# A change to a kernel

A Trainium2 kernel in raw Bass. Each change is traced through the code before it is run; then its result is given, and at the end why.

## The inputs

The reference program's inputs, by name, type and shape:

~~~text
x: float32 [4, 128, 512]
ctx_768: float32 [4, 2048, 384]
mask_BxS_bf1: bool [4, 128]
mask_BxS2_bf1: bool [4, 2048]
L0_xattn_Wq: float32 [512, 128]
L0_xattn_Wk: float32 [384, 128]
L0_xattn_Wv: float32 [384, 512]
L0_xattn_W_film_in: float32 [512, 1024]
L0_xattn_b_film_in: float32 [1024]
L0_xattn_W_film_out: float32 [512, 1024]
L0_xattn_b_film_out: float32 [1024]
L0_xattn_g_norm_in: float32 [512]
L0_xattn_b_norm_in: float32 [512]
L0_xattn_g_norm_out: float32 [512]
L0_xattn_b_norm_out: float32 [512]
L0_xattn_g_ffn: float32 [512]
L0_xattn_b_ffn: float32 [512]
L0_xattn_W1: float32 [512, 2048]
L0_xattn_b1: float32 [2048]
L0_xattn_W2: float32 [2048, 512]
L0_xattn_b2: float32 [512]
L0_xattn_log_dt: float32 [512]
L0_xattn_A_re: float32 [512, 64]
L0_xattn_A_im: float32 [512, 64]
L0_xattn_C_re: float32 [512, 64]
L0_xattn_C_im: float32 [512, 64]
L0_xattn_D_skip: float32 [512]
L0_xattn_mod_gate: float32 []
L0_attn_Wq: float32 [512, 512]
L0_attn_Wk: float32 [512, 512]
L0_attn_Wv: float32 [512, 512]
L0_attn_Wo: float32 [512, 512]
L0_ffn_gate_w: float32 [16, 512]
L0_ffn_w1: float32 [16, 512, 1024]
L0_ffn_w2: float32 [16, 1024, 512]
~~~

## The kernel

This version passes the check below. Parts that the changes do not touch are left out, as marked.

~~~python
import math
from contextlib import ExitStack
import numpy as np
import concourse.bass as bass
from concourse import mybir
P = 128
B, T, D = 4, 128, 512
G, DV = 2048, 384
XH, DH = 4, 32
TOPK = 32
NCH = 32
NST = 64
HID = 4 * D
NH = 16
E, F, CAP = 16, 1024, 80
KD = D // P
KV = DV // P
GC, GT = G // 512, G // P
NT = B * XH
LA, LB = 8, 16
SCALE = 1.0 / math.sqrt(DH)
EPS = 1e-5
MASKED = -1.0e30
TAKEN = -3.0e38
ROUND = float(1.5 * 2 ** 23)
TWO_PI = 6.283185
NSLOT = E * CAP
NROW = NSLOT + 2 * B * T
NXC = NSLOT // P
NPAIR, ROWS, TAIL = E // 2, 64, CAP - 64
FIRST = 2 * CAP + TAIL
XCH = [1] + [min((2 * CAP * (m + 1) + TAIL - 1) // P + 1, NXC) for m in range(1, NPAIR)] + [NXC]
GRP = [3 + 3 * m + XCH[m] - XCH[0] for m in range(NPAIR + 1)]
UP = [max(2 * m - 1, 0) for m in range(NPAIR)]
DOWN = [min(2 * m + 2, 2 * NPAIR - 1) for m in range(NPAIR)]
NPH, NSC = NT // 2, 5
VECS = ("b2", "g_out", "b_out")
PROJ = [("v", 0), ("v", 1), ("v", 2), ("q", 0), ("k", 0), ("v", 3)] + [(a, u) for u in range(1, 4) for a in "qk"]
PROJ_BANK = [6, 7, 6, 7, 6, 7, 6, 7, 6, 7, 6, 7]
CONST = {}
# ... lines 41 to 46 left out
NCONST = _at
NEAR = CONST["fxa"][0]
def shape_constants():
    c = np.zeros((P, NCONST), np.float32)
    def put(name, a):
        at, w = CONST[name]
        c[:, at:at + w] = a
# ... lines 54 to 85 left out
def sums_until(i):
    return 3 * (i // XH) + max(i % XH, 1)
def build(nc, I, out, xrows, yrows, kdram):
    fp32, bf16, u32, u8 = mybir.dt.float32, mybir.dt.bfloat16, mybir.dt.uint32, mybir.dt.uint8
    ALU, ACT, AX = mybir.AluOpType, mybir.ActivationFunctionType, mybir.AxisListType
    ctx = ExitStack()
    with ctx:
        def sb(name, shape, dt=fp32):
            return ctx.enter_context(nc.sbuf_tensor(name, shape, dt))
        class Sems(dict):
            def __missing__(self, name):
                self[name] = ctx.enter_context(nc.semaphore(name))
                return self[name]
        S_ = Sems()
        X = sb("X", [P, B, D])
        XT = sb("XT", [P, B, D])
        TT = sb("TT", [P, KD, D])
        QT = sb("QT", [P, B * T])
        CST = sb("CST", [P, NCONST])
        KA = sb("KA", [P, D])
        KP = sb("KP", [P, D])
        KB = sb("KB", [P, D])
        WQ = sb("WQ", [P, KD, P])
        WK = sb("WK", [P, KV, P])
        CCT = sb("CCT", [P, KV, B * T])
        CC = sb("CC", [P, DV])
        MU8 = sb("MU8", [P, G], u8)
        MROW = sb("MROW", [P, G], bf16)
        ONEB = sb("ONEB", [P, P], bf16)
        V32 = sb("V32", [P, 4, TOPK])
        FL = sb("FL", [P, 4])
        FQ = sb("FQ", [32, 4])
        SELB = sb("SELB", [P, B], bf16)
        FT = sb("FT", [32, 32])
        FTT = sb("FTT", [32, 32])
        FM = sb("FM", [1, 1], u32)
        EV = sb("EV", [P, TOPK])
        SM = sb("SM", [P, 4, 4])
        BN = sb("BN", [P, B, 6])
        MV = sb("MV", [P, B, 2])
        VE = sb("VE", [P, B])
        RS = sb("RS", [P, B])
        TM8 = sb("TM8", [P, B], u8)
        TM = sb("TM", [P, B])
        MG = sb("MG", [P, 1])
        DSK = sb("DSK", [P, KD])
        B1 = sb("B1", [P, HID // P])
        GFF = sb("GFF", [P, KD])
        BFF = sb("BFF", [P, KD])
# ... lines 135 to 138 left out
        PR = sb("PR", [P, B, E])
# ... lines 140 to 142 left out
        OH = sb("OH", [P, B, 2, E])
        PICK = sb("PICK", [P, B, E], bf16)
        TRIB = sb("TRIB", [P, P], bf16)
        RT = sb("RT", [P, B, E])
        RF = sb("RF", [P, B, E])
        R2 = sb("R2", [P, B, 2])
        SL = sb("SL", [P, B, 2])
        SLU = sb("SLU", [P, B, 2], u32)
        WT2 = sb("WT2", [P, B, 2])
        WS = sb("WS", [P, B, 4])
        EV3 = sb("EV3", [P, 1])
        GWT = sb("GWT", [P, KD, E])
        SCU = sb("SCU", [P, B, 2], u32)
        SC2 = sb("SC2", [P, B, 2])
        OKW = sb("OKW", [P, B, 2])
        LW = sb("LW", [P, B, 2])
        LS = sb("LS", [P, B, 2])
        IDB = sb("IDB", [P, P], bf16)
        CMB = sb("CMB", [P, P], bf16)
        WM = sb("WM", [P, 4, B])
        AR_W = 37888
        AR = sb("AR", [P, AR_W])
        def at(off, *shape):
            n = int(np.prod(shape))
            assert off + n <= AR_W
            v = AR[:, off:off + n]
            if len(shape) == 2:
                v = v.rearrange("p (a b) -> p a b", b=shape[1])
            elif len(shape) == 3:
                v = v.rearrange("p (a b c) -> p a b c", b=shape[1], c=shape[2])
            return v
        CTX = at(0, GT, DV)
        CXT = [at(6144, KV, 512), at(7680, KV, 512), at(0, KV, 512), at(1536, KV, 512)]
        KT = [at(9216, G), at(11264, G)]
        SC = [at(13312 + 2048 * n, G) for n in range(NSC)]
        W = [at(23552, G), X[:, :, :].rearrange("p b d -> p (b d)")]
        DS = TT[:, :, :].rearrange("p k d -> p (k d)")
        AT = at(25600, GT, P)
        XW = at(25600, G)
        ABC = at(25600, 4, D)
        SA = [at(31744 + 512 * n, D) for n in range(4)] + [CCT[:, n, :] for n in range(3)] \
            + [TT[:, n, :] for n in range(3)] + [at(31744 + 512 * n, D) for n in range(2)]
        ZT = at(27648, LB, P)
        MGN = at(29696, LB, P)
        PM = at(31744, P, LA)
        PW = at(32768, P, LA)
        AL, UT, A1, A2 = (at(33792 + 512 * n, D) for n in range(4))
        ZA = at(35840, P, LA)
        MA = at(36864, P, LA)
        KRAW = QT[:, :].rearrange("p (a b) -> p a b", b=P)
        KTD, DTE, RDEN = KA, KA, KP
        CAND = [KA[:, n * 256:(n + 1) * 256].rearrange("p (a b) -> p a b", b=8) for n in range(2)]
        RD = KP[:, :].rearrange("p (a b) -> p a b", b=LB)
        GRPS = P // 16
        GD = KB[:, :]
        WV = at(11264, KV, D)
        WFI = [at(6144 + 2 * D * k, 2 * D) for k in range(KD)]
        WFO = [at(o, 2 * D) for o in (19456, 20480, 13312, 14336)]
        G_IN, B_IN = at(10240, D), at(10752, D)
        BFI, BFO = at(29696, 2, D), at(30720, 2, D)
        CTT, XL = at(15360, KD, B * T), at(17408, B, D)
        U, US = [at(35840 + 512 * n, D) for n in range(4)], at(35328, D)
        GEL = at(0, HID // P, B * T)
        VEC = {n: at(11264 + 512 * k, D) for k, n in enumerate(VECS)}
        W1 = at(21504, KD, HID)
        W2 = at(29696, HID // P, D)
        WTR = at(21504, 4, KD, D)
        QA, KS, VA = at(29696, KD, B * T), at(31744, KD, B * T), at(33792, B, D)
        PB = at(35840, 4, B * T)
        PBT = at(13824, 4, B * T)
        ARC, AO = at(9728, B * T), at(19456, KD, B * T)
        ZRO = at(5632, D)
        XG = at(15872, NXC, D)
        XET = at(8192, KD, NSLOT + TAIL)
        EW = [at(0, 2, KD * F), at(29696, 2, KD * F), at(21504, 2, KD * F)]
        EW1 = [w.rearrange("p a (k n) -> p a k n", k=KD) for w in EW]
        EW2 = [w.rearrange("p a (k n) -> p a k n", k=F // P) for w in EW]
        GA = at(15872, B, 2, D)
        H, HTL = CCT[:, 0:2, :].rearrange("p a b -> p (a b)"), CCT[:, 2, :]
        HT = TT[:, 0:2, :].rearrange("p a (b c) -> p (a b) c", c=P)
        HTT = TT[:, 2, :].rearrange("p (a b) -> p a b", b=P)
        YT = [TT[:, 3, 0:256], TT[:, 3, 256:512]]
        Y = [XT[:, 0, :], XT[:, 1, :]]
        OWM, OWT = XT[:, 2, :], [XT[:, 3, :], KA[:, :]]
        OHF = at(13824, B, FIRST)
        OHM = KP[:, :].rearrange("p (a b) -> p a b", b=P)
        OHT = [v[:, :].rearrange("p (a b) -> p a b", b=P) for v in (KB, QT)]
        def c(name, rows=P):
            o, w = CONST[name]
            return CST[0:rows, o:o + w]
        ident = c("ident")
        PS = ctx.enter_context(nc.psum_tensor("PS", [P, 8, 512], fp32))
        block = ctx.enter_context(nc.Block())
        class Chain:
            def __init__(self, eng, name):
                self.eng, self.sem, self.n = eng, S_[name], 0
            def __call__(self, ins):
                self.n += 1
                ins.then_inc(self.sem, 1)
                self.eng.wait_ge(self.sem, self.n)
        @block.sync
        def _(eng):
            def load(dst, src, sem):
                eng.dma_start(dst, src).then_inc(S_[sem], 16)
            ctxv = I["ctx"].rearrange("b (j p) d -> b p j d", p=P)
            cxtv = I["ctxT"].rearrange("b (j p) g -> b p j g", p=P)
            def load_ctxT(n):
                b, k = divmod(n, GC)
                load(CXT[n if n < 4 else n % 2], cxtv[b, :, :, k * 512:k * 512 + 512],
                     f"ld_cxt{n if n < 4 else n % 2}")
            def load_ctx(b):
                for k in range(GC):
                    load(CTX[:, 4 * k:4 * k + 4, :], ctxv[b, :, 4 * k:4 * k + 4, :], f"ld_ctx{k}")
# ... lines 256 to 333 left out
            def load_half(s):
                for x in range(2):
                    if s in UP:
                        load(EW1[s % 3][:, x, :, :], w1v[2 * UP.index(s) + x], f"ld_e{s % 3}")
                    else:
                        load(EW2[s % 3][:, x, :, :], w2v[2 * DOWN.index(s) + x], f"ld_e{s % 3}")
# ... lines 340 to 348 left out
            for h in range(NXC // 2):
                lo = max(2 * h, 1)
                load(XG[:, lo:2 * h + 2, :], xgv[:, lo:2 * h + 2, :], f"ld_xg{h}")
            for s in range(3, 2 * NPAIR):
                if s - 3 in UP:
                    eng.wait_ge(S_["m1_ps"], UP.index(s - 3) + 1)
                else:
                    eng.wait_ge(S_["m2_ps"], DOWN.index(s - 3) + 1)
                load_half(s)
            for b in range(B):
# ... lines 359 to 362 left out
        def _(eng):
            link = Chain(eng, "pool_chain")
            def rstd(n, lo=0, hi=B):
                eng.wait_ge(S_["var"], n)
                eng.tensor_tensor(RS[:, lo:hi], VE[:, lo:hi], c("mhalf")[:, lo:hi], ALU.pow).then_inc(S_["rstd"], 1)
            def add_head(i):
# ... lines 369 to 372 left out
                if h == 1:
                    if b:
                        eng.wait_ge(S_["at_ps"], 4 * b)
                    else:
                        eng.wait_ge(S_["q_ps"], 2)
                    for half in (slice(0, G // 2), slice(G // 2, G)):
                        last = eng.tensor_tensor(DS[:, half], W[0][:, half], W[1][:, half], ALU.add)
                    last.then_inc(S_["added"], 1)
                else:
                    eng.wait_ge(S_["added"], sums_until(i) - 1)
                    for half in (slice(0, G // 2), slice(G // 2, G)):
                        last = eng.tensor_tensor(DS[:, half], DS[:, half], W[i % 2][:, half], ALU.add)
                    last.then_inc(S_["added"], 1)
            def fractions(q):
                eng.wait_ge(S_["whole"], q + 1)
                eng.tensor_tensor(ZA, ZA, MA, ALU.subtract).then_inc(S_["frac"], 1)
                for half in (slice(0, LB // 2), slice(LB // 2, LB)):
                    last = eng.tensor_tensor(ZT[:, half, :], ZT[:, half, :], MGN[:, half, :], ALU.subtract)
                last.then_inc(S_["frac"], 1)
            def magnitudes(q):
                eng.wait_ge(S_["trig"], 2 * q + 1)
                eng.tensor_tensor(PM, ZA, MA, ALU.mult).then_inc(S_["pm"], 1)
                eng.wait_ge(S_["pm"], q + 1)
                for lo, hi in ((0, NST), (NST, 0)):
                    eng.dma_start(PW[hi:hi + NST], PM[lo:lo + NST]).then_inc(S_["swap"], 16)
                eng.wait_ge(S_["trig"], 2 * q + 2)
                eng.tensor_tensor(ZT[:, 0:LB // 2, :], ZT[:, 0:LB // 2, :], MGN[:, 0:LB // 2, :], ALU.mult)
                eng.tensor_tensor(ZT[:, LB // 2:LB, :], ZT[:, LB // 2:LB, :], MGN[:, LB // 2:LB, :], ALU.mult)\
                   .then_inc(S_["steps"], 1)
            def powers(q):
                eng.wait_ge(S_["swap"], 32 * (q + 1))
                a1, a2 = (v[:, q * P:(q + 1) * P].unsqueeze(2).broadcast_to([P, P, LA]) for v in (A1, A2))
                link(eng.tensor_tensor(PM, PM, a1, ALU.mult))
                link(eng.tensor_tensor(PW, PW, a2, ALU.mult))
                eng.tensor_tensor(PM, PM, PW, ALU.subtract).then_inc(S_["powers"], 1)
            def gains(b):
                eng.wait_ge(S_["xn"], b + 1)
                link(eng.tensor_tensor(XL[:, b, :], XL[:, b, :], G_IN, ALU.mult))
                eng.tensor_tensor(XL[:, b, :], XL[:, b, :], B_IN, ALU.add).then_inc(S_["xlg"], 1)
# ... lines 412 to 482 left out
                rstd(8 + 2 * b, b, b + 1)
                rstd(9 + 2 * b, b, b + 1)
            for b in range(B):
                rstd(16 + b, b, b + 1)
            eng.wait_ge(S_["st_zero"], 16)
            eng.wait_ge(S_["slots"], 1)
            for b in range(B):
                for k in range(2):
                    eng.indirect_dma_start(xrows, bass.IndirectOffsetOnAxis(ap=SCU[:, b, k:k + 1], axis=0),
                                           XL[:, b, :], None).then_inc(S_["st_x"], 16)
            eng.wait_ge(S_["gslots"], 1)
            eng.wait_ge(S_["xg_ps"], NXC - 1)
            eng.wait_ge(S_["st_y0"], 16 * 6 * (NPAIR // 2))
            eng.wait_ge(S_["st_y1"], 16 * 6 * (NPAIR // 2 - 1))
            for b in range(B):
                for k in range(2):
                    eng.indirect_dma_start(GA[:, b, k, :], None, yrows, bass.IndirectOffsetOnAxis(
                        ap=SLU[:, b, k:k + 1], axis=0)).then_inc(S_[f"ld_g{b}"], 16)
        @block.scalar
        def _(eng):
            link = Chain(eng, "act_chain")
            def columns(b, bank, ps, done):
                eng.wait_ge(S_[ps], b + 1)
                eng.activation(TT[:, :, b * T:(b + 1) * T], PS[:, bank, :].rearrange("p (a b) -> p a b", b=T),
                               ACT.Copy).then_inc(S_[done], 1)
            def context_keys(b, chunks):
                for k in chunks:
                    n = GC * b + k
                    eng.wait_ge(S_["kt_ps"], n + 1)
                    if k == 0 and b >= 2:
                        eng.wait_ge(S_["s_ps"], 2 * GC * (b - 1))
                    eng.activation(KT[b % 2][:, k * 512:(k + 1) * 512], PS[:, 4 + n % 2, :], ACT.Copy)\
                       .then_inc(S_["kt_sb"], 1)
            def scores(m, chunks):
                for k in chunks:
                    n = GC * m + k
                    eng.wait_ge(S_["s_ps"], n + 1)
                    for j in range(2):
                        i = 2 * m + j
                        if k == 0 and i >= NSC:
                            eng.wait_ge(S_["masked"], i - NSC + 1)
                        eng.activation(SC[i % NSC][:, k * 512:(k + 1) * 512], PS[:, 2 * (k % 2) + j, :], ACT.Copy)\
                           .then_inc(S_["s_sb"], 1)
            def exponentials(m):
                eng.wait_ge(S_["topk"], m + 1)
                pair = [(i, V32[:, i % 4, :], SM[:, i % 4, :]) for i in (2 * m, 2 * m + 1)]
                for i, v, a in pair:
                    link(eng.activation(a[:, 0:1], v[:, 0:1], ACT.Copy, scale=-SCALE))
                for i, v, a in pair:
                    link(eng.activation(EV[:, :], v, ACT.Exp, bias=a[:, 0:1], scale=SCALE, accum_out=a[:, 1:2]))
# ... lines 533 to 541 left out
            def attended_rows(b, part):
                for k in part:
                    eng.wait_ge(S_["at_ps"], 4 * b + k + 1)
                    if b and k == 0:
                        eng.wait_ge(S_["cc_ps"], b)
                    eng.activation(AT[:, 4 * k:4 * k + 4, :], PS[:, 5 + k % 2, :]
                                   .rearrange("p (a b) -> p a b", b=P), ACT.Copy).then_inc(S_["at_sb"], 1)
            def attended(b):
                eng.wait_ge(S_["cc_ps"], b + 1)
                eng.activation(CC[:, :], PS[:, 6, 0:DV], ACT.Copy, scale=TM[:, b:b + 1]).then_inc(S_["cc_sb"], 1)
                eng.wait_ge(S_["cct_ps"], b + 1)
                eng.activation(CCT[:, :, b * T:(b + 1) * T], PS[:, 6, 0:DV].rearrange("p (a b) -> p a b", b=P),
                               ACT.Copy).then_inc(S_["cct_sb"], 1)
            def lag_turns(q):
                ut = UT[:, q * P:(q + 1) * P]
                if q:
                    eng.wait_ge(S_["g_ps"], q)
                for k in range(LA):
                    eng.activation(ZA[:, :, k], ut, ACT.Identity, bias=c("off1"), scale=float(LB * k))
            def step_turns(q):
                ut = UT[:, q * P:(q + 1) * P]
                for k in range(LB):
                    last = eng.activation(ZT[:, k, :], ut, ACT.Identity, bias=c("off1"), scale=float(k))
                last.then_inc(S_["turn"], 1)
            def powers(q):
                al = AL[:, q * P:(q + 1) * P]
                eng.wait_ge(S_["frac"], 2 * q + 2)
                link(eng.activation(ZA, ZA, ACT.Sin, scale=TWO_PI))
                link(eng.activation(ZT, ZT, ACT.Sin, scale=TWO_PI))
                eng.preload_act_table_set("natural_log_exp_and_others")
                for k in range(LA):
                    last = eng.activation(MA[:, :, k], al, ACT.Exp, scale=float(LB * k))
                last.then_inc(S_["trig"], 1)
                for k in range(LB):
                    last = eng.activation(MGN[:, k, :], al, ACT.Exp, scale=float(k))
                last.then_inc(S_["trig"], 1)
            def text_columns(b, bank):
                eng.wait_ge(S_["tr_ps"], b + 1)
                eng.activation(TT[:, :, b * T:(b + 1) * T], PS[:, bank, :].rearrange("p (a b) -> p a b", b=T),
                               ACT.Copy).then_inc(S_["tr_sb"], 1)
            eng.wait_ge(S_["ld_x"], 16)
            eng.dma_start(DTE[:, :], I["log_dt"].partition_broadcast(P)).then_inc(S_["ld_dt"], 16)
# ... lines 584 to 591 left out
            eng.wait_ge(S_["q_ps"], 1)
            eng.activation(QT[:, 0:T], PS[:, 6, 0:T], ACT.Copy).then_inc(S_["q_sb"], 1)
            eng.wait_ge(S_["ut"], 1)
            lag_turns(0)
# ... lines 596 to 606 left out
            for m in range(NPH + 1):
# ... lines 608 to 628 left out
                else:
# ... lines 630 to 636 left out
                    if m == 0:
                        for b in range(1, B):
                            text_columns(b, (5, 7)[b % 2])
                        eng.wait_ge(S_["q_ps"], 2)
                        eng.activation(QT[:, T:B * T], PS[:, 6, T:B * T], ACT.Copy).then_inc(S_["q_sb"], 1)
                    if m == 2:
                        eng.wait_ge(S_["ld_small"], 16 * 7)
                        link(eng.activation(TM[:, :], TM8[:, :], ACT.Copy))
                    if 2 <= q < 4:
                        attended(q - 2)
# ... lines 647 to 650 left out
            for k in range(KD):
                eng.wait_ge(S_["ct_ps"], k + 1)
                eng.activation(CTT[:, k, 0:3 * T], PS[:, k, 0:3 * T], ACT.Copy, scale=MG[:, 0:1])\
                   .then_inc(S_["ct_sb"], 1)
            eng.wait_ge(S_["ld_bf"], 32)
            for v in (BFI, BFO):
                eng.activation(v[:, 0, :], v[:, 0, :], ACT.Identity, bias=c("one"), scale=MG[:, 0:1])\
                   .then_inc(S_["gate"], 1)
                eng.activation(v[:, 1, :], v[:, 1, :], ACT.Copy, scale=MG[:, 0:1]).then_inc(S_["gate"], 1)
            attended_rows(3, range(4))
            attended(3)
            eng.wait_ge(S_["kt2_ps"], 1)
            eng.activation(KTD[:, :], PS[:, 5, :], ACT.Copy).then_inc(S_["ktd"], 1)
            eng.wait_ge(S_["ct_ps"], KD + 1)
            eng.activation(CTT[:, :, 3 * T:B * T], PS[:, 0, :].rearrange("p (a b) -> p a b", b=T),
                           ACT.Copy, scale=MG[:, 0:1]).then_inc(S_["ct_sb"], 1)
            eng.wait_ge(S_["spec_ps"], 1)
            for dst, bank in ((KA, 4), (KP, 5), (KB, 7)):
                eng.activation(dst[:, :], PS[:, bank, :], ACT.Copy).then_inc(S_["spec"], 1)
            def ffn_columns(b):
                eng.wait_ge(S_["th_ps"], b + 1)
                for k in range(KD):
                    last = eng.activation(TT[:, k, b * T:(b + 1) * T], PS[:, 5, k * P:(k + 1) * P], ACT.Identity,
                                          bias=BFF[:, k:k + 1], scale=GFF[:, k:k + 1])
                last.then_inc(S_["th_sb"], 1)
# ... lines 676 to 684 left out
            def projected(n):
                a, u = PROJ[n]
                dst = {"q": QA, "k": KS, "v": VA}[a]
                eng.wait_ge(S_["qkv_ps"], n + 1)
                eng.activation(dst[:, u, :], PS[:, PROJ_BANK[n], :], ACT.Copy).then_inc(S_["qkv_sb"], 1)
            def exponents(u):
                for j in range(4):
                    eng.wait_ge(S_["a_shift"], 4 * u + j + 1)
                    eng.activation(PB[:, j, :], PB[:, j, :], ACT.Exp, scale=SCALE).then_inc(S_["a_exp"], 1)
            def row_reciprocals(u):
                eng.wait_ge(S_["av_ps"], u + 1)
                if u:
                    eng.wait_ge(S_["ao_sb"], u)
                link(eng.activation(ARC, PS[:, 7, :], ACT.Ln))
                eng.activation(ARC, ARC, ACT.Exp, scale=-1.0).then_inc(S_["a_rec"], 1)
            def weights(u, part):
                for j in part:
                    eng.wait_ge(S_["pt_ps"], 4 * u + j + 1)
                    if u and j == 0:
                        eng.wait_ge(S_["av_ps"], u)
                    eng.activation(PBT[:, j, :], PS[:, 4 + j % 2, :], ACT.Copy).then_inc(S_["pt_sb"], 1)
            for n in range(3):
                projected(n)
# ... lines 708 to 733 left out
            for j in range(2):
                eng.wait_ge(S_["first_ps"], j + 1)
                eng.activation(XET[:, 2 * j:2 * j + 2, 0:FIRST], PS[:, j, 0:2 * FIRST]
                               .rearrange("p (a b) -> p a b", b=FIRST), ACT.Copy).then_inc(S_["first_sb"], 1)
            def pair_gelu(m):
                eng.wait_ge(S_["m1_ps"], m + 1)
                if m:
                    eng.wait_ge(S_["ht_ps"], 3 * m)
                eng.activation(H[:, 0:512], PS[:, 4, :], ACT.Gelu).then_inc(S_["h_sb"], 1)
                eng.activation(H[:, 512:1024], PS[:, 5, :], ACT.Gelu).then_inc(S_["h_sb"], 1)
                eng.activation(HTL, PS[:, 6, :], ACT.Gelu).then_inc(S_["h_sb"], 1)
            pair_gelu(0)
            for m in range(NPAIR):
                if m + 1 < NPAIR:
                    pair_gelu(m + 1)
                y, yt, st = Y[m % 2], YT[m % 2], f"st_y{m % 2}"
                eng.wait_ge(S_["m2_ps"], m + 1)
                if m >= 2:
                    eng.wait_ge(S_[st], 16 * 6 * (m // 2))
                eng.activation(y, PS[:, m % 2, :], ACT.Copy).then_inc(S_["y_sb"], 1)
                eng.activation(yt, PS[:, 2, 0:256], ACT.Copy).then_inc(S_["y_sb"], 1)
                if m + 1 < NPAIR:
                    eng.wait_ge(S_["y_sb"], 2 * (m + 1))
                    for x in range(2):
                        r = (2 * m + x) * CAP
                        eng.dma_start(yrows[r:r + ROWS, :], y[ROWS * x:ROWS * x + ROWS, :]).then_inc(S_[st], 16)
                        for n in range(2):
                            q = ROWS * x + 32 * n
                            eng.dma_start(yrows[r + ROWS:r + CAP, 256 * n:256 * n + 256], yt[q:q + TAIL, :])\
                               .then_inc(S_[st], 16)
        @block.vector
        def _(eng):
            link = Chain(eng, "dve_chain")
            exact_link = Chain(eng, "exact_chain")
            count = [0]
            def stats(src, b):
                count[0] += 1
                link(eng.bn_stats(out=BN[:, b, :], in_=src[:, b, :]))
                link(eng.bn_aggr(out=MV[:, b, :], in_=BN[:, b, :]))
                eng.tensor_scalar(VE[:, b:b + 1], MV[:, b, 1:2], EPS, None, ALU.add).then_inc(S_["var"], 1)
                return count[0]
            def normal(src, b, n, gain=None, bias=None, done=None):
                eng.wait_ge(S_["rstd"], n)
                last = eng.tensor_scalar(XL[:, b, :], src[:, b, :], MV[:, b, 0:1], RS[:, b:b + 1],
                                         ALU.subtract, ALU.mult)
                if gain is not None:
                    link(last)
                    link(eng.tensor_tensor(XL[:, b, :], XL[:, b, :], gain, ALU.mult))
                    last = eng.tensor_tensor(XL[:, b, :], XL[:, b, :], bias, ALU.add)
                if done:
                    last.then_inc(S_[done], 1)
                else:
                    link(last)
            def exact(i):
                s, v = SC[i % NSC], V32[:, i % 4, :]
                n0 = exact_link.n
                for r in range(TOPK // 8):
                    src = s if r == 0 else XW
                    exact_link(eng.max(v[:, 8 * r:8 * r + 8], src))
                    exact_link(eng.match_replace(out=XW, in_to_replace=v[:, 8 * r:8 * r + 8], in_values=src,
                                                 imm_value=TAKEN))
                exact_link(eng.tensor_scalar(XW, XW, TAKEN, None, ALU.is_equal))
                exact_link(eng.tensor_scalar(XW, XW, -TAKEN, TAKEN, ALU.mult, ALU.add))
                exact_link(eng.tensor_tensor(s, s, XW, ALU.add))
                return exact_link.n - n0
            def chunk_maxima(i):
                s, per = SC[i % NSC], 512 * NCH // G
                for k in range(GC):
                    eng.wait_ge(S_["s_sb"], 2 * (GC * (i // 2) + k) + i % 2 + 1)
                    for n in range(per * k, per * (k + 1)):
                        last = eng.max(CAND[0][:, n, :], s[:, n * G // NCH:(n + 1) * G // NCH])
                link(last)
# ... lines 806 to 836 left out
            def masked(i):
                eng.wait_ge(S_["e_done"], i + 1)
                eng.scalar_tensor_tensor(out=W[i % 2], in0=SC[i % NSC], in1=W[i % 2],
                                         scalar=V32[:, i % 4, TOPK - 1:TOPK],
                                         op0=ALU.is_ge, op1=ALU.mult).then_inc(S_["masked"], 1)
            def whole(q):
                eng.wait_ge(S_["turn"], q + 1)
                link(eng.tensor_scalar(MA, ZA, ROUND, -ROUND, ALU.add, ALU.add))
                eng.tensor_scalar(MGN, ZT, ROUND, -ROUND, ALU.add, ALU.add).then_inc(S_["whole"], 1)
            def diagonal(q):
                eng.wait_ge(S_["g_ps"], q + 1)
                m = c("diag").unsqueeze(1).broadcast_to([P, P, 4])
                link(eng.tensor_tensor(GD.rearrange("p (a b) -> p a b", b=4),
                                       PS[:, 7, :].rearrange("p (a b) -> p a b", b=4), m, ALU.mult))
                eng.reduce_sum(RD[:, GRPS * q:GRPS * (q + 1), :],
                               GD.rearrange("p (a b c) -> p a b c", b=LB, c=4), AX.X).then_inc(S_["diag"], 1)
# ... lines 853 to 910 left out
            def modulate(b):
                xl = XL[:, b, :]
                eng.wait_ge(S_["xlg"], b + 1)
                eng.wait_ge(S_["fi_ps"], b + 1)
                link(tt(US, PS[:, 0, :], BFI[:, 0, :], add))
                link(tt(xl, xl, US, mul))
                link(tt(xl, PS[:, 1, :], xl, add))
                tt(xl, xl, BFI[:, 1, :], add).then_inc(S_["x2"], 1)
            def last_powers():
                eng.wait_ge(S_["swap"], 32 * 4)
                a1, a2 = (v[:, 3 * P:4 * P].unsqueeze(2).broadcast_to([P, P, LA]) for v in (A1, A2))
                link(tt(PM, PM, a1, mul))
                link(tt(PW, PW, a2, mul))
                tt(PM, PM, PW, sub).then_inc(S_["powers"], 1)
# ... lines 925 to 964 left out
            def shift(u):
                for j in range(4):
                    n = 4 * u + j
                    s = PS[:, j, :].rearrange("p (a b) -> p a b", b=T)
                    eng.wait_ge(S_["as_ps"], n + 1)
                    link(eng.reduce_max(WM[:, j, :], s, AX.X))
                    if u:
                        eng.wait_ge(S_["pt_ps"], n - 3)
                    tt(PB[:, j, :].rearrange("p (a b) -> p a b", b=T), s,
                       WM[:, j, :].unsqueeze(2).broadcast_to([P, B, T]), sub).then_inc(S_["a_shift"], 1)
# ... lines 975 to 988 left out
            for b in range(B):
# ... lines 990 to 992 left out
                if b >= 2:
                    r = slice(0, 3) if b == 2 else slice(3, B)
                    n = r.stop - r.start
                    link(eng.tensor_copy(I8F[:, r, :], I8[:, r, 0:2]))
# ... lines 997 to 1002 left out
            link(eng.scalar_tensor_tensor(out=RT[:, :, :], in0=PS[:, 6, 0:B * E].rearrange("p (a b) -> p a b", b=E),
                                          scalar=1.0, in1=PICK[:, :, :], op0=add, op1=mul))
            for x, lo, w in ((0, 0, CAP), (1, CAP, CAP), (2, 2 * CAP, TAIL)):
                tt(OHF[:, :, lo:lo + w], c("slot")[:, 1:w + 1].unsqueeze(1).broadcast_to([P, B, w]),
                   RT[:, :, x:x + 1].broadcast_to([P, B, w]), ALU.is_equal).then_inc(S_["ohf"], 1)
            for k in range(2):
                link(tt(RF[:, :, :], RT[:, :, :], OH[:, :, k, :], mul))
                link(eng.reduce_sum(R2[:, :, k], RF[:, :, :], AX.X))
            link(ts(OKW[:, :, :], R2[:, :, :], float(CAP + 1), None, ALU.is_lt))
            spare = c("spare").rearrange("p (a b) -> p a b", b=2)
            link(eng.scalar_tensor_tensor(out=SL[:, :, :], in0=I8F[:, :, :], scalar=float(CAP), in1=R2[:, :, :],
# ... lines 1014 to 1041 left out
            def row_columns(n, g):
                lo = max(n * P, FIRST)
                eng.wait_ge(S_["xg_ps"], n)
                eng.tensor_copy(XET[:, :, lo:(n + 1) * P], PS[:, (3, 7)[g % 2], :]
                                .rearrange("p (a b) -> p a b", b=P)[:, :, lo - n * P:P]).then_inc(S_["tg_sb"], 1)
# ... lines 1047 to 1066 left out
        def _(eng):
            mm = eng.matmul
            def tr(dst, src, rows=P, **kw):
                return eng.transpose(dst, src, c("ident", rows)[:, 0:rows])
            def text_columns(b, bank):
                eng.wait_ge(S_["xt"], b + 1)
                for k in range(KD):
                    last = tr(PS[:, bank, k * P:(k + 1) * P], XT[:, b, k * P:(k + 1) * P])
                last.then_inc(S_["tr_ps"], 1)
            def queries(lo, hi):
                eng.wait_ge(S_["tr_sb"], hi)
                for k in range(KD):
                    last = mm(PS[:, 6, lo * T:hi * T], WQ[:, k, :], TT[:, k, lo * T:hi * T],
                              start=k == 0, stop=k == KD - 1)
                last.then_inc(S_["q_ps"], 1)
            def columns(b, bank, xl, done):
                eng.wait_ge(S_["xl"], xl + b + 1)
                for k in range(KD):
                    last = tr(PS[:, bank, k * P:(k + 1) * P], XL[:, b, k * P:(k + 1) * P])
                last.then_inc(S_[done], 1)
            def context_keys(b, chunks):
                for k in chunks:
                    n = GC * b + k
                    slot = n if n < 4 else n % 2
                    eng.wait_ge(S_[f"ld_cxt{slot}"], 16 * (n // 2 if n >= 4 else 1) if slot < 2 else 16)
                    if n >= 2:
                        eng.wait_ge(S_["kt_sb"], n - 1)
                    for j in range(KV):
                        last = mm(PS[:, 4 + n % 2, :], WK[:, j, :], CXT[slot][:, j, :],
                                  start=j == 0, stop=j == KV - 1)
                    last.then_inc(S_["kt_ps"], 1)
# ... lines 1098 to 1115 left out
            def attended_rows(b, part):
                eng.wait_ge(S_["added"], 3 * (b + 1))
                eng.wait_ge(S_["kt_sb"], GC * min(b + 3, B))
                eng.wait_ge(S_["cct_sb"], b)
                for k in part:
                    if k >= 2:
                        eng.wait_ge(S_["at_sb"], 4 * b + k - 1)
                    for g in range(4):
                        n = 4 * k + g
                        last = tr(PS[:, 5 + k % 2, g * P:(g + 1) * P], DS[:, n * P:(n + 1) * P])
                    last.then_inc(S_["at_ps"], 1)
            def context_rows(b):
                eng.wait_ge(S_["at_sb"], 4 * (b + 1))
                for g in range(GT):
                    if g % 4 == 0:
                        eng.wait_ge(S_[f"ld_ctx{g // 4}"], 16 * (b + 1))
                    last = mm(PS[:, 6, 0:DV], AT[:, g, :], CTX[:, g, :], start=g == 0, stop=g == GT - 1)
                last.then_inc(S_["cc_ps"], 1)
            def attended(b):
                eng.wait_ge(S_["cc_sb"], b + 1)
                for k in range(KV):
                    last = tr(PS[:, 6, k * P:(k + 1) * P], CC[:, k * P:(k + 1) * P])
                last.then_inc(S_["cct_ps"], 1)
            def lags(q):
                eng.wait_ge(S_["powers"], q + 1)
                eng.wait_ge(S_["steps"], q + 1)
                if q:
                    eng.wait_ge(S_["diag"], q)
                for g in range(GRPS):
                    for j in range(4):
                        d = slice(16 * g + 4 * j, 16 * g + 4 * j + 4)
                        last = mm(PS[32 * j:32 * j + 32, 7, 64 * g:64 * g + 64],
                                  PM[:, d, :].rearrange("p m a -> p (m a)"), ZT[:, :, d], start=True, stop=True)
                last.then_inc(S_["g_ps"], 1)
# ... lines 1150 to 1162 left out
            for m in range(NPH + 1):
# ... lines 1164 to 1174 left out
                else:
# ... lines 1176 to 1189 left out
                    if 1 <= q < 4:
                        lags(q - 1)
            def film(b, w, bank, sem):
                for j in range(2):
                    for k in range(KD):
                        last = mm(PS[:, bank + j, :], CTT[:, k, b * T:(b + 1) * T], w[k][:, j * D:(j + 1) * D],
                                  start=k == 0, stop=k == KD - 1)
                last.then_inc(S_[sem], 1)
            def film_in(b):
                if b:
                    eng.wait_ge(S_["x2"], b)
                eng.wait_ge(S_["ct_sb"], KD if b < 1 else KD + 1)
                film(b, WFI, 0, "fi_ps")
            def film_out(b):
                eng.wait_ge(S_["x3"], b)
                film(b, WFO, 6, "fo_ps")
            def transform(b):
                eng.wait_ge(S_["x2"], b + 1)
                eng.wait_ge(S_["yf"], b)
                for n, m in enumerate(("fxa", "fxb")):
                    last = mm(PS[:, 2 + n, :], c(m), XL[:, b, :], start=True, stop=True)
                last.then_inc(S_["xf_ps"], 1)
            def inverse(b):
                eng.wait_ge(S_["yf"], b + 1)
                eng.wait_ge(S_["x3"], b)
                mm(PS[:, 4, :], c("ga"), U[0], start=True, stop=False)
                mm(PS[:, 4, :], c("gb"), U[2], start=False, stop=True).then_inc(S_["y_ps"], 1)
            eng.wait_ge(S_["ld_wv"], 16)
            eng.wait_ge(S_["cct_sb"], 3)
# ... lines 1219 to 1242 left out
            eng.wait_ge(S_["ktd"], 1)
            for m, bank in (("fxa", 4), ("fkp", 5), ("fkb", 7)):
                last = mm(PS[:, bank, :], c(m), KTD[:, :], start=True, stop=True)
            last.then_inc(S_["spec_ps"], 1)
            film_in(1)
# ... lines 1248 to 1260 left out
            def up(f, lo, hi):
                for k in range(KD):
                    last = mm(PS[:, f % 8, lo * T:hi * T], W1[:, k, f * P:(f + 1) * P], TT[:, k, lo * T:hi * T],
                              start=k == 0, stop=k == KD - 1)
                return last
# ... lines 1266 to 1287 left out
            def project(n):
                a, u = PROJ[n]
                if n >= 2:
                    eng.wait_ge(S_["qkv_sb"], n - 1)
                for k in range(KD):
                    if a == "v":
                        last = mm(PS[:, PROJ_BANK[n], :], TT[:, k, u * P:(u + 1) * P], WTR[:, 2, k, :],
                                  start=k == 0, stop=k == KD - 1)
                    else:
                        last = mm(PS[:, PROJ_BANK[n], :], WTR[:, "qk".index(a), k, u * P:(u + 1) * P], TT[:, k, :],
                                  start=k == 0, stop=k == KD - 1)
                last.then_inc(S_["qkv_ps"], 1)
# ... lines 1300 to 1309 left out
            def block_scores(u):
                eng.wait_ge(S_["qkv_sb"], 5 if u == 0 else 6 + 2 * u)
                for j in range(4):
                    if u:
                        eng.wait_ge(S_["a_shift"], 4 * u - 3 + j)
                    mm(PS[:, j, :].rearrange("p (a b) -> p a b", b=T), IDB[:, :],
                       CMB[:, :].unsqueeze(1).broadcast_to([P, B, T]), start=True, stop=False)
                for b in range(B):
                    t = slice(b * T, (b + 1) * T)
                    for j in range(4):
                        r = slice(DH * j, DH * j + DH)
                        last = mm(PS[:, j, t], QA[r, u, t], KS[r, u, t], start=False, stop=b == B - 1)
                        if b == B - 1:
                            last.then_inc(S_["as_ps"], 1)
            def block_transposes(u, part):
                for j in part:
                    n = 4 * u + j
                    eng.wait_ge(S_["a_exp"], n + 1)
                    if n >= 2:
                        eng.wait_ge(S_["pt_sb"], n - 1)
                    for b in range(B):
                        last = tr(PS[:, 4 + j % 2, b * P:(b + 1) * P], PB[:, j, b * T:(b + 1) * T])
                    last.then_inc(S_["pt_ps"], 1)
            def output(b, ks):
                t = slice(b * T, (b + 1) * T)
                if ks[0] == 0:
                    eng.wait_ge(S_["a_shift"], 13 + b)
                for k in ks:
                    last = mm(PS[:, b, :], AO[:, k, t], WTR[:, 3, k, :], start=k == 0, stop=k == KD - 1)
                if ks[-1] == KD - 1:
                    last.then_inc(S_["o_ps"], 1)
            def block_values(u):
# ... lines 1342 to 1345 left out
                for b in range(B):
                    t = slice(b * T, (b + 1) * T)
                    for j in range(4):
                        r, h = slice(DH * j, DH * j + DH), 4 * u + j
                        mm(PS[r, 6, t], VA[:, b, DH * h:DH * h + DH], PBT[:, j, t], start=True, stop=True)
                for j in range(4):
                    r = slice(DH * j, DH * j + DH)
                    last = mm(PS[r, 7, :], c("ones")[:, 0:DH], PBT[:, j, :], start=True, stop=True)
                last.then_inc(S_["av_ps"], 1)
            eng.wait_ge(S_["maskb"], 3)
# ... lines 1356 to 1383 left out
            def gate(b):
                eng.wait_ge(S_["tm_sb"], b + 1)
                for k in range(KD):
                    last = mm(PS[:, 6 + b // 3, b % 3 * E:(b % 3 + 1) * E], TT[:, k, b * T:(b + 1) * T], GWT[:, k, :],
                              start=k == 0, stop=k == KD - 1)
                return last
# ... lines 1390 to 1402 left out
            def row_columns(n, g):
                eng.wait_ge(S_[f"ld_xg{n // 2}"], 16)
                if g >= 2:
                    eng.wait_ge(S_["tg_sb"], g - 1)
                for k in range(KD):
                    last = tr(PS[:, (3, 7)[g % 2], k * P:(k + 1) * P], XG[:, n, k * P:(k + 1) * P])
                last.then_inc(S_["xg_ps"], 1)
            def pair_up(m):
                w, a, s = EW1[UP[m] % 3], 2 * m * CAP, UP[m]
                eng.wait_ge(S_[f"ld_e{s % 3}"], 32 * (s // 3 + 1))
                if m:
                    eng.wait_ge(S_["tg_sb"], GRP[m] - 3)
                    eng.wait_ge(S_["h_sb"], 3 * m)
                else:
                    eng.wait_ge(S_["first_sb"], 2)
                for j in range(2):
                    for k in range(KD):
                        for q in range(4):
                            x, at_ = q // 2, a + CAP * (q // 2) + 32 * (q % 2)
                            mm(PS[32 * q:32 * q + 32, 4 + j, :], XET[:, k, at_:at_ + 32],
                               w[:, x, k, 512 * j:512 * j + 512], start=k == 0, stop=k == KD - 1)
                for k in range(KD):
                    for q in range(4):
                        x, j, at_ = q // 2, q % 2, a + CAP * (q // 2) + ROWS
                        last = mm(PS[32 * q:32 * q + 32, 6, :], XET[:, k, at_:at_ + 32],
                                  w[:, x, k, 512 * j:512 * j + 512], start=k == 0, stop=k == KD - 1)
                last.then_inc(S_["m1_ps"], 1)
            def pair_down(m):
                w, s = EW2[DOWN[m] % 3], DOWN[m]
                eng.wait_ge(S_[f"ld_e{s % 3}"], 32 * (s // 3 + 1))
                eng.wait_ge(S_["tg_sb"], GRP[m + 1])
                if m:
                    eng.wait_ge(S_["y_sb"], 2 * m)
                for f in range(F // P):
                    for q in range(4):
                        mm(PS[32 * q:32 * q + 32, m % 2, :], HT[:, f, 32 * q:32 * q + 32], w[:, q // 2, f, :],
                           start=f == 0, stop=f == F // P - 1)
                for f in range(F // P):
                    for q in range(4):
                        x, n = q // 2, q % 2
                        at_ = ROWS * x + 32 * (f // 4)
                        last = mm(PS[32 * q:32 * q + 32, 2, 0:256], HTT[:, f % 4, at_:at_ + 32],
                                  w[:, x, f, 256 * n:256 * n + 256], start=f == 0, stop=f == F // P - 1)
                last.then_inc(S_["m2_ps"], 1)
            eng.wait_ge(S_["ohf"], 3)
            for j in range(2):
                for x in range(2):
                    k = 2 * j + x
                    for b in range(B):
                        last = mm(PS[:, j, x * FIRST:(x + 1) * FIRST], XL[:, b, k * P:(k + 1) * P], OHF[:, b, :],
                                  start=b == 0, stop=b == B - 1)
                last.then_inc(S_["first_ps"], 1)
            pair_up(0)
            eng.wait_ge(S_["ohl"], 1)
            for n, src in enumerate((OHM, OHT[0], OHT[1])):
                if n == 2:
                    eng.wait_ge(S_["tg_sb"], 1)
                for b in range(B):
                    last = tr(PS[:, (3, 7)[n % 2], b * P:(b + 1) * P], src[:, b, :])
                last.then_inc(S_["ow_ps"], 1)
            for m in range(NPAIR):
                for n in range(XCH[m], XCH[m + 1]):
                    row_columns(n, GRP[m] + n - XCH[m])
                eng.wait_ge(S_["h_sb"], 3 * (m + 1))
                for j in range(3):
                    g = GRP[m + 1] - 3 + j
                    eng.wait_ge(S_["tg_sb"], g - 1)
                    for f in range(4):
                        src = H[:, (4 * j + f) * P:(4 * j + f + 1) * P] if j < 2 else HTL[:, f * P:(f + 1) * P]
                        last = tr(PS[:, (3, 7)[g % 2], f * P:(f + 1) * P], src)
                    last.then_inc(S_["ht_ps"], 1)
                if m + 1 < NPAIR:
                    pair_up(m + 1)
                pair_down(m)
            eng.wait_ge(S_["y_sb"], 2 * NPAIR)
            for b in range(B):
                t, bank = slice(b * T, (b + 1) * T), (4, 5, 3, 7)[b]
                mm(PS[:, bank, :], OWM[:, t], Y[(NPAIR - 1) % 2], start=True, stop=False)
                mm(PS[:, bank, 0:256], OWT[0][:, t], YT[(NPAIR - 1) % 2], start=False, stop=False)
                mm(PS[:, bank, 256:512], OWT[1][:, t], YT[(NPAIR - 1) % 2], start=False, stop=True)\
                    .then_inc(S_["last_ps"], 1)
_ARGS = {"x": "x", "ctx": "ctx_768", "ctxT": "ctx_768", "mask_x": "mask_BxS_bf1", "mask_ctx": "mask_BxS2_bf1",
         "Wq": "L0_xattn_Wq", "Wk": "L0_xattn_Wk", "Wv": "L0_xattn_Wv", "W_film_in": "L0_xattn_W_film_in",
         "b_film_in": "L0_xattn_b_film_in", "W_film_out": "L0_xattn_W_film_out",
         "b_film_out": "L0_xattn_b_film_out", "g_in": "L0_xattn_g_norm_in", "b_in": "L0_xattn_b_norm_in",
         "g_out": "L0_xattn_g_norm_out", "b_out": "L0_xattn_b_norm_out", "g_ffn": "L0_xattn_g_ffn",
         "b_ffn": "L0_xattn_b_ffn", "W1": "L0_xattn_W1", "b1": "L0_xattn_b1", "W2": "L0_xattn_W2",
         "b2": "L0_xattn_b2", "log_dt": "L0_xattn_log_dt", "A_re": "L0_xattn_A_re", "A_im": "L0_xattn_A_im",
         "C_re": "L0_xattn_C_re", "C_im": "L0_xattn_C_im", "D_skip": "L0_xattn_D_skip",
         "mod_gate": "L0_xattn_mod_gate", "Aq": "L0_attn_Wq", "Ak": "L0_attn_Wk", "Av": "L0_attn_Wv",
         "Ao": "L0_attn_Wo", "gate_w": "L0_ffn_gate_w", "w1": "L0_ffn_w1", "w2": "L0_ffn_w2"}
def kernel(**inputs):
    import numpy as _np
    import concourse.bacc as _bacc
    from concourse import mybir as _mybir
    from concourse.bass_utils import run_bass_kernel_spmd as _run
    nc = _bacc.Bacc("TRN2", target_bir_lowering=False, num_devices=1)
    arrays, aps = {}, {}
    for name, arg in _ARGS.items():
# ... lines 1502 to 1514 left out
        aps[name] = nc.dram_tensor(f"in_{name}", a.shape, _mybir.dt.from_np(a.dtype), kind="ExternalInput").ap()
    arrays["in_consts"] = shape_constants()
    aps["consts"] = nc.dram_tensor("in_consts", (P, NCONST), _mybir.dt.float32, kind="ExternalInput").ap()
    out = nc.dram_tensor("out", (B, T, D), _mybir.dt.float32, kind="ExternalOutput").ap()
    xrows = nc.dram_tensor("token_rows", (NROW, D), _mybir.dt.float32, kind="Internal").ap()
    yrows = nc.dram_tensor("expert_rows", (NSLOT - 2 * CAP, D), _mybir.dt.float32, kind="Internal").ap()
    kdram = nc.dram_tensor("s4d_kernel", (D, LA * LB), _mybir.dt.float32, kind="Internal").ap()
    build(nc, aps, out, xrows, yrows, kdram)
    r = _run(nc, [arrays], core_ids=[0])
    return r.results[0]["out"]
~~~

## The check

Each version is built for the chip and then run in the instruction-level simulator with its race detector on. The run must end, and the outputs must be finite and agree with the reference within bounds. A version can fail by a data race, a semaphore race, a deadlock, NaN or inf, wrong values, a read of memory that it has not written, or a refusal by the build. The simulator fills memory that was never written with NaN and refuses most reads of bytes that still belong to an earlier tile.

## Change 1, to the kernel above

~~~diff
--- before.py
+++ after.py
@@ -495,6 +495,8 @@
             eng.wait_ge(S_["st_y0"], 16 * 6 * (NPAIR // 2))
             eng.wait_ge(S_["st_y1"], 16 * 6 * (NPAIR // 2 - 1))
             for b in range(B):
+                if b == B // 2:
+                    eng.wait_ge(S_["m2_ps"], NPAIR)
                 for k in range(2):
                     eng.indirect_dma_start(GA[:, b, k, :], None, yrows, bass.IndirectOffsetOnAxis(
                         ap=SLU[:, b, k:k + 1], axis=0)).then_inc(S_[f"ld_g{b}"], 16)
@@ -747,20 +749,25 @@
                 if m + 1 < NPAIR:
                     pair_gelu(m + 1)
                 y, yt, st = Y[m % 2], YT[m % 2], f"st_y{m % 2}"
-                eng.wait_ge(S_["m2_ps"], m + 1)
+                eng.wait_ge(S_["mt_ps"], m + 1)
                 if m >= 2:
                     eng.wait_ge(S_[st], 16 * 6 * (m // 2))
-                eng.activation(y, PS[:, m % 2, :], ACT.Copy).then_inc(S_["y_sb"], 1)
                 eng.activation(yt, PS[:, 2, 0:256], ACT.Copy).then_inc(S_["y_sb"], 1)
                 if m + 1 < NPAIR:
-                    eng.wait_ge(S_["y_sb"], 2 * (m + 1))
+                    eng.wait_ge(S_["y_sb"], 2 * m + 1)
+                    for x in range(2):
+                        r = (2 * m + x) * CAP + ROWS
+                        for n in range(2):
+                            q = ROWS * x + 32 * n
+                            eng.dma_start(yrows[r:r + TAIL, 256 * n:256 * n + 256], yt[q:q + TAIL, :])\
+                               .then_inc(S_[st], 16)
+                eng.wait_ge(S_["m2_ps"], m + 1)
+                eng.activation(y, PS[:, m % 2, :], ACT.Copy).then_inc(S_["y_sb"], 1)
+                if m + 1 < NPAIR:
+                    eng.wait_ge(S_["y_sb"], 2 * m + 2)
                     for x in range(2):
                         r = (2 * m + x) * CAP
                         eng.dma_start(yrows[r:r + ROWS, :], y[ROWS * x:ROWS * x + ROWS, :]).then_inc(S_[st], 16)
-                        for n in range(2):
-                            q = ROWS * x + 32 * n
-                            eng.dma_start(yrows[r + ROWS:r + CAP, 256 * n:256 * n + 256], yt[q:q + TAIL, :])\
-                               .then_inc(S_[st], 16)
         @block.vector
         def _(eng):
             link = Chain(eng, "dve_chain")
@@ -1435,14 +1442,15 @@
                     eng.wait_ge(S_["y_sb"], 2 * m)
                 for f in range(F // P):
                     for q in range(4):
-                        mm(PS[32 * q:32 * q + 32, m % 2, :], HT[:, f, 32 * q:32 * q + 32], w[:, q // 2, f, :],
-                           start=f == 0, stop=f == F // P - 1)
-                for f in range(F // P):
-                    for q in range(4):
                         x, n = q // 2, q % 2
                         at_ = ROWS * x + 32 * (f // 4)
                         last = mm(PS[32 * q:32 * q + 32, 2, 0:256], HTT[:, f % 4, at_:at_ + 32],
                                   w[:, x, f, 256 * n:256 * n + 256], start=f == 0, stop=f == F // P - 1)
+                last.then_inc(S_["mt_ps"], 1)
+                for f in range(F // P):
+                    for q in range(4):
+                        last = mm(PS[32 * q:32 * q + 32, m % 2, :], HT[:, f, 32 * q:32 * q + 32], w[:, q // 2, f, :],
+                                  start=f == 0, stop=f == F // P - 1)
                 last.then_inc(S_["m2_ps"], 1)
             eng.wait_ge(S_["ohf"], 3)
             for j in range(2):
@@ -1474,12 +1482,16 @@
                 if m + 1 < NPAIR:
                     pair_up(m + 1)
                 pair_down(m)
+            bank = (4, 5, 3, 7)
+            eng.wait_ge(S_["y_sb"], 2 * NPAIR - 1)
+            for s in range(B):
+                for q in range(4):
+                    b, n, r = (q + s) % B, q % 2, slice(32 * q, 32 * q + 32)
+                    mm(PS[:, bank[b], 256 * n:256 * n + 256], OWT[n][r, b * T:(b + 1) * T],
+                       YT[(NPAIR - 1) % 2][r, :], start=s == 0, stop=False)
             eng.wait_ge(S_["y_sb"], 2 * NPAIR)
             for b in range(B):
-                t, bank = slice(b * T, (b + 1) * T), (4, 5, 3, 7)[b]
-                mm(PS[:, bank, :], OWM[:, t], Y[(NPAIR - 1) % 2], start=True, stop=False)
-                mm(PS[:, bank, 0:256], OWT[0][:, t], YT[(NPAIR - 1) % 2], start=False, stop=False)
-                mm(PS[:, bank, 256:512], OWT[1][:, t], YT[(NPAIR - 1) % 2], start=False, stop=True)\
+                mm(PS[:, bank[b], :], OWM[:, b * T:(b + 1) * T], Y[(NPAIR - 1) % 2], start=False, stop=True)\
                     .then_inc(S_["last_ps"], 1)
 _ARGS = {"x": "x", "ctx": "ctx_768", "ctxT": "ctx_768", "mask_x": "mask_BxS_bf1", "mask_ctx": "mask_BxS2_bf1",
          "Wq": "L0_xattn_Wq", "Wk": "L0_xattn_Wk", "Wv": "L0_xattn_Wv", "W_film_in": "L0_xattn_W_film_in",
~~~

### Trace

1. The diff, hunk by hunk.
- Hunk 1, GpSimd: adds `wait_ge(S_["m2_ps"], NPAIR)` before the gathers of b = 2, 3 into `GA`.
- Hunk 2, ScalarE: the first wait moves to a new semaphore `mt_ps`. The `yt` copy (bank 2) and its four stores come first; then `m2_ps`, the `y` copy (bank m % 2) and two stores. `y_sb` counts swap meaning.
- Hunk 3, TensorE `pair_down`: the tail group (bank 2, reads `HTT`) comes first and increments `mt_ps`. The main group (bank m % 2, reads `HT`) increments `m2_ps`.
- Hunk 4, TensorE end: 16 matmuls with K = 32 rows at partitions 32q, into half-banks of 4, 5, 3, 7, `start=s == 0`. Then four full-bank `OWM` matmuls with `start=False`.

2. Counts. E = 16, NPAIR = 8, TAIL = 16. `mt_ps` and `m2_ps` each get one increment per m, up to 8. `y_sb` still gets two per m: 2m+1 after `yt`, 2m+2 after `y`. Each m < 7 still issues 4 + 2 = 6 stores on `st_y{m % 2}`. So `16 * 6 * (m // 2)` and GpSimd's 384 (m = 0, 2, 4, 6) and 288 (m = 1, 3, 5) still match. At m = 2, ScalarE waits for 96 before it issues any store of m = 2, so only the six stores of m = 0 can fill that count.

3. PSUM in `pair_down`. Can ScalarE read bank 2 while TensorE writes it? The `yt` copy follows `mt_ps` ≥ m+1. TensorE is then on bank m % 2, 0 or 1. The next write of bank 2 is in `pair_down(m+1)` behind `y_sb` ≥ 2(m+1), which covers both copies. Weights are released on `m2_ps`, which is still attached to the last matmul that reads `w`. Each quadrant's group opens with `start=f == 0`. No conflict here.

4. Deadlock? ScalarE at m: `pair_gelu(m+1)` needs `m1_ps` m+2 and `ht_ps` 3(m+1). TensorE gives both before `pair_down(m)`, which needs `y_sb` 2m from ScalarE's trip m−1. At the end TensorE waits for 15 and then 16. ScalarE reaches 15 after `mt_ps` 8 and 16 after `m2_ps` 8, both issued earlier. GpSimd's `m2_ps` ≥ 8 does not depend on the gathers in the printed lines. There is no cycle. The added wait only delays the gathers.

5. `YT[1]` reads. They follow `y_sb` ≥ 15, the `yt` copy of m = 7, which writes all 128 partitions × 256 columns. The writers of `OWM` and `OWT` in VectorE are left out. They correspond to evacuations g = 0, 1, 2 on `tg_sb`. `pair_down(7)` waits for `tg_sb` ≥ GRP[8], which also frees banks 3 and 7. Banks 4 and 5 were last read by `pair_gelu(7)`, covered by `h_sb` ≥ 24.

6. The new loop by hand, as (q: bank, half n):
- s = 0, start: q0: 4, n0; q1: 5, n1; q2: 3, n0; q3: 7, n1.
- s = 1: q0: 5, n0; q1: 3, n1; q2: 7, n0; q3: 4, n1.
- s = 2: q0: 3, n0; q1: 7, n1; q2: 4, n0; q3: 5, n1.
- s = 3: q0: 7, n0; q1: 4, n1; q2: 5, n0; q3: 3, n1.

Every (b, q) pair appears once.

7. Written-bits. The Trainium skill, "PSUM — Partial Sum Buffer", says a first matmul clears the bits of the whole bank over the quadrants written, and a later one overwrites where bits are clear and adds where they are set. M = 128, so all four quadrants clear. Bank 4: s0 writes n0, s1 overwrites n1, s2 adds n0, s3 adds n1. Bank 5: s0 writes n1, s1 overwrites n0, s2 adds n1, s3 adds n0. Banks 3 and 7 follow the same pattern. `OWM` then adds onto 512 set columns. The flags are sound.

8. Values. The old code contracted `OWT[n]` over all 128 rows into half n. The new code keeps only quadrants with q % 2 == n. In `pair_down`, quadrant q holds `x, n = q // 2, q % 2`, so rows 32q.. of `yt` are column half q % 2 of expert x. A correct old result requires `OWT[n]` to be zero on quadrants of the other parity, or it would add the wrong half. The dropped products are therefore zero contributions. The sums agree.

9. Operand legality. `OWT[n][r, ...]` and `YT[1][r, :]` both start at partition 32q, and the output starts at partition 0. These are row tiles (32q, 0), K = 32, M = 128, N = 256. The Trainium skill, "TensorE: Matmul & The Clock Gate", allows starts 0/32/64/96 and says matmuls in distinct row groups run concurrently.

10. Do different row tiles write one bank without ordering? Bank 4 is written by row tile 0 (s0), tile 3 (s1), tile 2 (s2) and tile 1 (s3). No `then_inc` or `wait_ge` stands anywhere inside the 16 matmuls. The closest pair: q1 at s0 writes bank 5, and q0 at s1 writes bank 5 three instructions later. The PSUM page of the Trainium skill says different row tiles cannot access one bank at once, software must synchronise them, and a collision was measured for two such writes to one bank × quadrant. Every write here spans all four quadrants, and disjoint columns do not help.

11. Does tile occupancy close it? q0 at s1 must follow q0 at s0 on row tile 0. q1 at s0 starts only a few nanoseconds after q0 at s0 and has the same length. It can therefore still be writing bank 5 when q0 at s1 begins writing there. Start and completion in program order do not give completion before the next start. The printed `block_scores` loop differs: row tile j always writes bank j there, so two 32-row tiles never share a bank. The rotation `(q + s) % B` is new and has no wait behind it.

12. The `OWM` matmuls come after `y_sb` ≥ 16, which depends on ScalarE and not on the 16 row-tile matmuls. They use the full array in another tiling mode, a lesser concern than step 10. The reader of `last_ps` is left out; it still receives four increments.

13. Weighing. Counts, cycles, written-bits and sums close (steps 2 to 8). What stays open is the unsynchronised writes into banks 4, 5, 3 and 7 from different row tiles, first bank 5 at s0 q1 against s1 q0. The rotation spaces same-bank writes three or four instructions apart, and the detector may count that queue distance as order, in which case the version passes. With no semaphore between row tiles sharing a bank, the forecast is a PSUM bank conflict reported as a data race.

Verdict before the run: it fails with a data race (chance of passing: 42 in 100).

### Result

The version failed with a data race.

~~~text
PsumBankConflict: PSUM bank conflict (core 0): PE WRITE(PS) and the earlier PE WRITE(PS) both use PSUM bank 5, partitions 0-31, and nothing orders them: the earlier instruction is PE instruction #2135 and engine PE is only synchronized with PE instructions through #2101. PSUM collision: two Tensor Engine matmuls from different row tiles (stationary operands at SBUF partitions 32 and 0, tiling mode 32x128) write the same PSUM bank quadrant (partitions 0-127 and 0-127) without ordering. The PE array runs different row tiles of one tiling mode concurrently; on trn2 this is NRT error 1004 (PSUM_COLLISION) at 4 or more fp32 columns per matmul and silently wrong sums at 1-2 columns.
Prior Instruction I-6289 :  PE Matmult out=[dt.float32@PS_set+2816:[[4096, 128], [1, 256]]] in=[dt.float32@TT_set+67328:[[2048, 32], [1, 256]], dt.float32@KA_set+16512:[[512, 32], [1, 128]]] start_tensor_calc=True stop_tensor_calc=False tile_size=(32, 128) tile_position=(32, 0) 
Current Instruction I-6292 :  PE Matmult out=[dt.float32@PS_set+2560:[[4096, 128], [1, 256]]] in=[dt.float32@TT_set+1792:[[2048, 32], [1, 256]], dt.float32@XT_set+1664:[[2048, 32], [1, 128]]] start_tensor_calc=False stop_tensor_calc=False tile_size=(32, 128) tile_position=(0, 0) 
~~~

## Trying a fix

Step 10 found this: PE #2135 (row tile 32, s = 0, q1, PS+2816) and the later row tile 0 write (s = 1, q0, PS+2560) meet in bank 5. A semaphore wait is needed after each s round; `mt_ps`, finished at NPAIR by then, can carry its count.

~~~diff
--- before.py
+++ after.py
@@ -1488,6 +1488,8 @@
                 for q in range(4):
                     b, n, r = (q + s) % B, q % 2, slice(32 * q, 32 * q + 32)
-                    mm(PS[:, bank[b], 256 * n:256 * n + 256], OWT[n][r, b * T:(b + 1) * T],
-                       YT[(NPAIR - 1) % 2][r, :], start=s == 0, stop=False)
+                    last = mm(PS[:, bank[b], 256 * n:256 * n + 256], OWT[n][r, b * T:(b + 1) * T],
+                              YT[(NPAIR - 1) % 2][r, :], start=s == 0, stop=False)
+                last.then_inc(S_["mt_ps"], 1)
+                eng.wait_ge(S_["mt_ps"], NPAIR + s + 1)
             eng.wait_ge(S_["y_sb"], 2 * NPAIR)
             for b in range(B):
~~~

Within a round the four row tiles write four different banks. Matmuls complete in program order, so the increment on q = 3 covers its round, and the fourth wait also separates the `OWM` writes. `mt_ps` runs from 8 to 12; ScalarE's last wait on it precedes `y_sb` 15, hence every new increment. No semaphore is added. The remaining risk is a fault in left-out readers or the half-bank sums that the first one hid. Chance of passing: 88 in 100.

The patched version passed the check.

The run confirms that four round increments on `mt_ps` order the writes and that `mt_ps` can carry them; the patched version was not run on a chip. The patch cures the fault and keeps the split into row tiles and the early tail. It gives up overlap between rounds. "needed after each s round" holds by the rule for the first three, since in each next round a different row tile writes every bank again; the failed run shows it for the first only. No run tested whether the fourth wait, before `OWM`, is needed. No other printed place shows the slip.

## Why change 1 failed

The rule that decides the case comes from the Trainium skill, "PSUM — Partial Sum Buffer": different row tiles may not access one bank at once, and software must synchronise them.

In the passing kernel these products took all 128 rows, so no second row tile existed. A chip would be harmed too whenever the writes overlap: 256 columns is well over the 4 at which the page reports error 1004 (not run).

The trace in hindsight. Steps 10 and 11 decided it and named the exact pair.

Step 13 is false in "spaces same-bank writes three or four instructions apart": the gaps are three or seven (bank 4 is written at positions 0, 7, 10, 13). Its doubt that the detector may count queue distance as order is settled: it does not.

Step 5 rested on left-out writers of `OWM` and `OWT`. Step 8's zero quadrants were inferred from the old result; the patched version still drops those products and its outputs agree within bounds, which bears the step out. Step 12's lesser concern, `OWM` matmuls after row-tile matmuls, was not tested alone, since the patched version waits between them.

To carry over. When a 128-row matmul is split into 32-row tiles, list the bank each row tile writes on every trip. Two different row tiles of one tiling mode writing one bank and quadrant need a semaphore wait or an explicit drain between them; program order and disjoint columns do not separate them.
